# A change to a kernel

A Trainium2 kernel in raw Bass. Each change is traced through the code before it is run; then its result is given, and at the end why.

## The inputs

The reference program's inputs, by name, type and shape:

~~~text
x: float32 [128, 128, 128]
adj: float32 [128, 128, 128]
L0_gnn_W_w: float32 [128, 128]
L0_gnn_W_b: float32 [128]
L0_gnn_a_w: float32 [256]
L0_gnn_a_b: float32 [1]
L0_ffn_ln_w: float32 [128]
L0_ffn_ln_b: float32 [128]
L0_ffn_W: float32 [128, 128]
L0_ffn_b: float32 [128]
L1_gnn_weight: float32 [256, 128]
L1_gnn_bias: float32 [128]
L1_ffn_Wr: float32 [128, 8]
L1_ffn_br: float32 [8]
L1_ffn_ln_g: float32 [8, 128]
L1_ffn_ln_b: float32 [8, 128]
L1_ffn_W1: float32 [8, 128, 512]
L1_ffn_b1: float32 [8, 512]
L1_ffn_W2: float32 [8, 512, 128]
L1_ffn_b2: float32 [8, 128]
~~~

## The kernel

This version passes the check below. Parts that the changes do not touch are left out, as marked.

~~~python
from contextlib import ExitStack
import concourse.bass as bass
from concourse import mybir
F32 = mybir.dt.float32
BF16 = mybir.dt.bfloat16
I32 = mybir.dt.int32
U32 = mybir.dt.uint32
F32R = mybir.dt.float32r
ALU = mybir.AluOpType
ACT = mybir.ActivationFunctionType
AX = mybir.AxisListType
P = 128
EPS = 1e-5
def network(nc, x, adj, W_w, W_b, a_w, a_b, ln_w, ln_b, F_W, F_b, G_w, G_b,
            R_w, R_b, E_g, E_b, E_W1, E_b1, E_W2, E_b2, out):
    B, N, D = x.shape
    assert N == P and D == P
    TILES = 8
    STREAMS = B // TILES
    ITERS = 30
    STEPS = STREAMS * ITERS
    NE = R_w.shape[1]
    H = E_W1.shape[2]
    HC = H // P
    TOKENS = B * N
    SLAB = 256
    SUBS = SLAB // P
    TOKEN, WEIGHT, SCALE, OFFSET = D, D + 1, D + 3, D + 4
    ROW = D + 5
    EXP_F, EXP_E = D, D + 1
    REGION = TOKENS + SLAB
    CHOICE = NE * REGION + SLAB
    SLABS = (TOKENS + NE * (SLAB - 1)) // SLAB
    SLABS += -SLABS % 4
    FAR = 1 << 20
    HELD, RING = 5, 4
    AWAY = STREAMS - HELD - RING
    def adj_slot(s):
        return s if s < HELD else HELD + (s - HELD) % RING
    def late_slot(s):
        return (s - HELD) % HELD
    with ExitStack() as ctx:
        def sb(name, shape, dt=F32):
            return ctx.enter_context(nc.sbuf_tensor(name, shape, dt))
        def sem(name):
            return ctx.enter_context(nc.semaphore(name))
        psum = ctx.enter_context(nc.psum_tensor("psum", [P, 8, 512], F32))
        def banks(first, n):
            return psum[:, first:first + n, :].rearrange("p b (t d) -> p (b t) d", d=D)
        def banks_of(first, width):
            return psum[:, first:first + 2, 0:3 * width].rearrange("p b (t d) -> p b t d", d=width)
        def bank_of(first, width):
            return psum[:, first + 2, 0:2 * width].rearrange("p (t d) -> p t d", d=width)
        ring = [banks(2 * j, 2) for j in range(4)]
        GW, NW = D + 2, D + 2
# ... lines 56 to 58 left out
        psQ, psM = ring[1], ring[2]
        psL = psum[:, 6, 0:TILES * NE].rearrange("p (t e) -> p t e", e=NE)
        psR = psum[:, 7, 0:TILES * 2 * NE].rearrange("p (t e) -> p t e", e=2 * NE)
        resid_all = sb("resid", [P, STREAMS, TILES, D])
        resid = [resid_all[:, s] for s in range(STREAMS)]
        state = [sb(f"state{s}", [P, TILES, ROW]) for s in range(STREAMS)]
        values = [t[:, :, 0:D] for t in state]
        turned_at = nc.sbuf_base
        turned_all = sb("turned", [P, 4, TILES, D])
        turned = [turned_all[:, j] for j in range(4)]
        adjT_all = sb("adjT", [P, HELD + RING, TILES, N])
        adjT = [adjT_all[:, j] for j in range(HELD + RING)]
        w1_parts = [nc.alloc_sbuf_tensor_at(f"w1_parts{j}", [P, 2, H], F32R, offset=turned_at + 4096 * j)
                    for j in range(2)]
        rows_T = [nc.alloc_sbuf_tensor_at(f"rows_T{j}", [P, 2, SLAB], F32R, offset=turned_at + 8192 + 2048 * j)
                  for j in range(2)]
        pair_stats = [sb(f"pair_stats{j}", [P, TILES // 2, 6]) for j in range(4)]
        x1_stats = [sb(f"x1_stats{j}", [P, TILES // 2, 6]) for j in range(4)]
        x_var = [sb(f"x_var{j}", [P, TILES]) for j in range(4)]
# ... lines 78 to 89 left out
        ident = sb("ident", [P, P])
# ... lines 91 to 116 left out
        slab_e = sb("slab_e", [P, 2, SLABS])
        slab_0 = sb("slab_0", [P, 2, SLABS])
        slab_row = sb("slab_row", [P, 2, SLABS], I32)
        slab_exp = sb("slab_exp", [P, 2 * SLABS], I32)
        tokens_out = [sb(f"tokens_out{j}", [P, SUBS], I32) for j in range(4)]
        pad = sb("pad", [P, SUBS, ROW], I32)
        PARAMS = 2 + HC
# ... lines 124 to 128 left out
        bias_mv = [sb(f"bias_mv{j}", [P, 4, P], BF16) for j in range(2)]
        def part(t, first, n):
            return t.rearrange("p t d -> p (t d)")[:, first:first + n]
        def by_tile(v, n):
            return v.rearrange("p (t d) -> p t d", t=n)
        prep_a, prep_b, prep_c = adjT[HELD], adjT[HELD + 1], adjT[HELD + 2]
# ... lines 135 to 151 left out
        before = part(turned[2], 0, SLABS * NE).rearrange("p (j e) -> p j e", e=NE)
        def over_resid(first, n):
            return resid_all[:, first:first + n].rearrange("p s t d -> p (s t d)")
        w1_all = over_resid(0, 4).rearrange("p (e h) -> p e h", e=NE)
        w2_all = over_resid(4, 4).rearrange("p (e c d) -> p e c d", e=NE, c=HC)
        b2_all = over_resid(8, 1).rearrange("p (e d) -> p e d", e=NE)
        rows_in = [by_tile(over_resid(9 + q // 2, 1)[:, 512 * (q % 2):512 * (q % 2) + SUBS * ROW], SUBS) for q in range(4)]
        normed = [by_tile(over_resid(11, 1)[:, SLAB * j:SLAB * (j + 1)], SUBS) for j in range(2)]
        turned_32 = [over_resid(11, 1)[:, SLAB * (2 + j):SLAB * (3 + j)] for j in range(2)]
        hidden = [over_resid(12 + j, 1).rearrange("p (c n) -> p c n", c=HC) for j in range(2)]
        y_out = [by_tile(over_resid(14, 1)[:, SLAB * q:SLAB * (q + 1)], SUBS) for q in range(4)]
        y_sum = [by_tile(over_resid(15, 1)[:, SLAB * j:SLAB * (j + 1)], SUBS) for j in range(2)]
        psX = [psum[:, j, 0:SLAB] for j in range(2)]
        psH = [psum[:, 2 + c, 0:SLAB] for c in range(HC)]
        psY = [by_tile(psum[:, 6 + j, 0:SLAB], SUBS) for j in range(2)]
        sorted_rows = nc.dram_tensor("sorted_rows", (2 * CHOICE, ROW), F32, kind="Internal").ap()
        adjT_dram = nc.dram_tensor("adjT_dram", (AWAY, P, TILES * N), F32, kind="Internal").ap()
# ... lines 169 to 218 left out
        x3_ready = sem("x3_ready")
# ... lines 220 to 234 left out
        scattered = [sem(f"scattered{k}") for k in range(2)]
        total_psum = sem("total_psum")
        table_step = sem("table_step")
        tables_ready = sem("tables_ready")
        pads_in = [sem(f"pads_in{k}") for k in range(2)]
        experts_in = [sem(f"experts_in{j}") for j in range(3)]
        slab_in = [sem(f"slab_in{q}") for q in range(4)]
        rows_normed = sem("rows_normed")
        slab_flip = sem("slab_flip")
        slab_32 = sem("slab_32")
        slab_hi = sem("slab_hi")
        w1_hi = sem("w1_hi")
        w1_split = sem("w1_split")
        slab_turned = sem("slab_turned")
        hidden_psum = sem("hidden_psum")
        hidden_ready = sem("hidden_ready")
        y_psum = sem("y_psum")
        y_biased = sem("y_biased")
        y_ready = sem("y_ready")
        y_stored = [sem(f"y_stored{q}") for q in range(4)]
# ... lines 255 to 257 left out
        A_STEPS, B_STEPS, C_STEPS = 3, 14, 3
        prep_ready = [0]
        block = ctx.enter_context(nc.Block())
        def wide(v, n=D):
            return v.unsqueeze(2).to_broadcast([P, v.shape[1], n])
        def halves(v):
            return v.rearrange("p (i h) -> p i h", h=2)
        def of_stats(t, which):
            return t[:, :, :].rearrange("p i (h e) -> p i h e", h=2)[:, :, :, which]
# ... lines 267 to 282 left out
        SILU_LAG, STATS_LAG, SCALE_LAG, FLIP_LAG, EVAC_LAG = 1, 2, 5, STREAMS - 3, STREAMS - 2
        POOL_TILES = 6
        PEEL_FROM, PEEL_EACH = STREAMS + 2, 3
        PEELED = PEEL_EACH * (GNN0_SLOTS - PEEL_FROM)
        Q_LAG, MIX_LAG, X3_LAG, ROWS_LAG, LOGIT_LAG, HOT_LAG, RANK_LAG, PLACE_LAG = 1, 2, 3, 4, 5, 6, 7, 8
        GNN1_SLOTS = STREAMS + PLACE_LAG
        def in_flight(k, *lags):
            return [k - lag if 0 <= k - lag < STREAMS else None for lag in lags]
        def stages(lags, k, base, peeled, tail):
            for lag in lags:
                j = k - lag
                if tail and j >= 0 or peeled and j < 0:
                    yield None, None
                else:
                    yield base + j, j % STREAMS
        @block.sync
        def _(sp):
            for dst, src in loads:
                sp.dma_start(dst, src).then_inc(weights_in, 16)
            for s in range(STREAMS):
                sp.dma_start(resid[s], xv[s]).then_inc(x_in[s], 16)
                sp.dma_start(values[s], av[s]).then_inc(adj_in[s], 16)
                if s == 0:
                    for dst, src in late_loads:
                        sp.dma_start(dst, src).then_inc(weights_late, 16)
            for j in range(AWAY):
                s = HELD + j
                sp.wait_ge(adjT_ready, s + 1)
                sp.dma_start(adjT_dram[j], adjT[adj_slot(s)].rearrange("p t d -> p (t d)")).then_inc(adj_away[j], 16)
            for j in range(AWAY):
                s = HELD + j
                sp.wait_ge(adj_away[j], 16)
                sp.wait_ge(mix_psum, s - HELD + 1)
                sp.dma_start(adjT[late_slot(s)].rearrange("p t d -> p (t d)"), adjT_dram[j]).then_inc(adj_back[j], 16)
            sp.wait_ge(x3_ready, 4)
            sp.dma_start(w1_all, E_W1.rearrange("e p h -> p e h")).then_inc(experts_in[0], 16)
            sp.wait_ge(x3_ready, 8)
            for e in range(NE):
                sp.dma_start(w2_all[:, e], E_W2[e].rearrange("(c p) d -> p c d", p=P)).then_inc(experts_in[1], 16)
            sp.wait_ge(x3_ready, 9)
            sp.dma_start(b2_all, E_b2.partition_broadcast(P)).then_inc(experts_in[2], 16)
            def fill(k):
                for e in range(NE + 1):
                    if e < NE:
                        c = k * NE + e
                        low = k * CHOICE + e * REGION
                        at = sp.value_load(pad_row[0:1, c:c + 1], min_val=low, max_val=low + TOKENS)
                        dst = sorted_rows[bass.ds(at, SLAB), :]
                    else:
                        dst = sorted_rows[k * CHOICE + NE * REGION:(k + 1) * CHOICE, :]
                    sp.dma_start(dst.rearrange("(t p) d -> p t d", t=SUBS),
                                 pad[:, :, :].bitcast(F32)).then_inc(pads_in[k], 16)
            def load_rows(k, j):
                at = sp.value_load(slab_row[0:1, k, j:j + 1], min_val=k * CHOICE,
                                   max_val=k * CHOICE + NE * REGION)
                sp.dma_start(rows_in[j % 4], sorted_rows[bass.ds(at, SLAB), :].rearrange("(t p) d -> p t d", p=P)
                             ).then_inc(slab_in[j % 4], 16)
            sp.wait_ge(tables_ready, 1)
            for k in range(2):
                fill(k)
            for k in range(2):
                sp.wait_ge(pads_in[k], 16 * (NE + 1))
                sp.wait_ge(scattered[k], 16 * STREAMS * TILES)
                for j in range(SLABS):
                    n = k * SLABS + j
                    if n >= 4:
                        sp.wait_ge(y_ready, n - 3)
                    load_rows(k, j)
            for q in range(4):
                sp.wait_ge(y_stored[q], 16 * SUBS * 2 * SLABS // 4)
        @block.gpsimd
        def _(pool):
            nc.gpsimd.memset(ident[:, :], 0.0).then_inc(pool_step, 1)
            nc.gpsimd.memset(minus_half[:, :], -0.5)
            nc.gpsimd.memset(minus_one[:, :], -1.0)
# ... lines 358 to 378 left out
            def rsqrt(dst, src, done, n):
                nc.gpsimd.tensor_tensor(dst, src, minus_half[:, 0:src.shape[1]], ALU.pow).then_inc(done, 1)
                pool.wait_ge(done, n + 1)
# ... lines 382 to 400 left out
            def iteration(base):
                for s in range(STREAMS):
                    pool.wait_ge(it_var, base + (s + 1))
                    nc.gpsimd.tensor_tensor(it_rstd[s % 8][:, :], it_vars[s % 4][:, :], minus_half[:, 0:TILES],
                                            ALU.pow).then_inc(it_pow, 1)
                    pool.wait_ge(it_pow, base + (s + 1))
                    nc.gpsimd.tensor_tensor(values[s][:, 0:POOL_TILES, :], values[s][:, 0:POOL_TILES, :],
                                            wide(it_rstd[s % 8][:, 0:POOL_TILES]), ALU.mult).then_inc(it_scaled, 1)
# ... lines 409 to 424 left out
            SCATTER_LAG = 6
# ... lines 426 to 469 left out
        def _(dve):
            chain = [0]
            def link(ins):
                chain[0] += 1
                ins.then_inc(prep_v, 1)
                dve.wait_ge(prep_v, chain[0])
# ... lines 476 to 519 left out
            def statistics(dst, src):
                for i in range(TILES // 2):
                    last = nc.vector.bn_stats(dst[:, i, :], src[:, 2 * i:2 * i + 2, :].rearrange("p t d -> p d t"))
                return last
            def variance(dst, src, scale=1.0 / D, offset=EPS):
                return nc.vector.tensor_scalar(halves(dst), of_stats(src, 2), scale, offset, ALU.mult, ALU.add)
# ... lines 526 to 614 left out
            def over_e(v):
                return v.unsqueeze(2).to_broadcast([P, TILES, NE])
            def over_t(v):
                return v.unsqueeze(1).to_broadcast([P, TILES, NE])
# ... lines 619 to 637 left out
            def route_a(s):
                c = s % 4
                linked, at = linker(a_step, s * A_STEPS)
                dve.wait_ge(x3_pow, s + 1)
                dve.wait_ge(logit_psum, s + 1)
                linked(nc.vector.tensor_tensor(logits[c][:, :, :], psL, over_e(row_rstd[c][:, 0, :]), ALU.mult))
                linked(nc.vector.tensor_tensor(logits[c][:, :, :], logits[c][:, :, :], over_t(br_b[:, :]), ALU.add))
                linked(nc.vector.tensor_reduce(edge[c][:, 0, :], logits[c][:, :, :], AX.X, ALU.max))
                assert at[0] == A_STEPS
                nc.vector.tensor_tensor(logits[c][:, :, :], logits[c][:, :, :], over_e(edge[c][:, 0, :]),
                                        ALU.subtract).then_inc(centred_logits, 1)
            def route_b(s):
                c = s % 4
                pr, ed, cd, ht = probs[c][:, :, :], edge[c], cand[:, :, :], hot[c]
                linked, at = linker(b_step, s * B_STEPS)
                dve.wait_ge(exps, s + 1)
                linked(nc.vector.tensor_reduce(ed[:, 1, :], pr, AX.X, ALU.add))
                linked(nc.vector.reciprocal(ed[:, 2, :], ed[:, 1, :]))
                linked(nc.vector.tensor_tensor(pr, pr, over_e(ed[:, 2, :]), ALU.mult))
                for k in range(2):
                    linked(nc.vector.tensor_reduce(ed[:, 3 + k, :], pr, AX.X, ALU.max))
                    linked(nc.vector.tensor_tensor(cd, pr, over_e(ed[:, 3 + k, :]), ALU.is_ge))
                    linked(nc.vector.tensor_tensor(cd, cd, over_t(descend[:, :]), ALU.mult))
                    linked(nc.vector.tensor_reduce(ed[:, 5 + k, :], cd, AX.X, ALU.max))
                    if k == 1:
                        nc.vector.tensor_tensor(ed[:, 7, :], ed[:, 3, :], ed[:, 4, :], ALU.add)
                    last = nc.vector.tensor_tensor(ht[:, :, k, :], over_t(descend[:, :]), over_e(ed[:, 5 + k, :]),
                                                   ALU.is_equal)
                    linked(last)
                    if k == 0:
                        linked(nc.vector.scalar_tensor_tensor(pr, ht[:, :, 0, :], -4.0, pr, ALU.mult, ALU.add))
                assert at[0] == B_STEPS
                nc.vector.reciprocal(ed[:, 1, :], ed[:, 7, :]).then_inc(hot_ready, 1)
                nc.vector.tensor_reduce(taken_new[c][:, :], ht[:, :, :, :].rearrange("p t k e -> p (k e) t"),
                                        AX.X, ALU.add)
# ... lines 673 to 699 left out
                    route_b(b)
                if a is not None:
                    route_a(a)
            table_at = [0]
            def table(ins):
                table_at[0] += 1
                ins.then_inc(table_step, 1)
                dve.wait_ge(table_step, table_at[0])
# ... lines 708 to 720 left out
            for k in range(2):
# ... lines 722 to 733 left out
                last = nc.vector.tensor_scalar(slab_exp[:, k * SLABS:(k + 1) * SLABS], slab_e[:, k, :], float(NE - 1),
                                               None, ALU.min)
            last.then_inc(tables_ready, 1)
            dve.wait_ge(tables_ready, 1)
            dve.wait_ge(experts_in[0], 16)
            dve.wait_ge(experts_in[2], 16)
            def expert_of(n):
                return dve.value_load(slab_exp[0:1, bass.ds(n, 1)], min_val=0, max_val=NE - 1)
            def normalize(j, q, b):
                rows = rows_in[q]
                dve.wait_ge(slab_in[q], j * 4 + 16)
                for t in range(SUBS):
                    last = nc.vector.tensor_scalar(normed[b][:, t, :], rows[:, t, 0:D], rows[:, t, SCALE:SCALE + 1],
                                                   rows[:, t, OFFSET:OFFSET + 1], ALU.mult, ALU.subtract)
                last.then_inc(rows_normed, 1)
            def split_weights(n, e, b, first):
                if not first:
                    dve.wait_ge(hidden_psum, (n - 1) * HC)
                dve.wait_ge(tables_ready, 1)
                w1 = w1_all[:, bass.ds(e, 1), :].rearrange("p o h -> p (o h)")
                nc.vector.tensor_copy(w1_parts[b][:, 0, :], w1).then_inc(w1_hi, 1)
                dve.wait_ge(w1_hi, n + 1)
                nc.vector.tensor_tensor(w1_parts[b][:, 1, :], w1, w1_parts[b][:, 0, :].bitcast(F32),
                                        ALU.subtract).then_inc(w1_split, 1)
            def split_rows(n, b):
                dve.wait_ge(slab_32, n + 1)
                nc.vector.tensor_copy(rows_T[b][:, 0, :], turned_32[b]).then_inc(slab_hi, 1)
                dve.wait_ge(slab_hi, n + 1)
                nc.vector.tensor_tensor(rows_T[b][:, 1, :], turned_32[b], rows_T[b][:, 0, :].bitcast(F32),
                                        ALU.subtract).then_inc(slab_turned, 1)
            def finish(j, n, q, e, again, k):
                rows = rows_in[q]
                dve.wait_ge(y_psum, n + 1)
                nc.vector.tensor_tensor(y_sum[q % 2], psY[q % 2], b2_all[:, bass.ds(e, 1), :].to_broadcast(
                    [P, SUBS, D]), ALU.add).then_inc(y_biased, 1)
                if again:
                    dve.wait_ge(y_stored[q], j * (4 * SUBS))
                nc.vector.tensor_copy(tokens_out[q][:, :], rows[:, :, TOKEN].bitcast(I32))
                dve.wait_ge(y_biased, n + 1)
                for t in range(SUBS):
                    weight = rows[:, t, WEIGHT + k:WEIGHT + k + 1]
                    if k == 0:
                        last = nc.vector.scalar_tensor_tensor(y_out[q][:, t, :], y_sum[q % 2][:, t, :], weight,
                                                              rows[:, t, 0:D], ALU.mult, ALU.add)
                    else:
                        last = nc.vector.tensor_scalar(y_out[q][:, t, :], y_sum[q % 2][:, t, :], weight, None, ALU.mult)
                last.then_inc(y_ready, 1)
            def step(j, q, k=0, back=True, again=True, early=False, left=4):
                if back:
                    m = j + (q - 2)
                    finish(j if q >= 2 else j - 4, m, (q - 2) % 4, expert_of(m), again, k)
                if left > 1:
                    m = j + (q + 1)
                    split_weights(m, expert_of(m), (q + 1) % 2, early)
                if left > 2:
                    normalize(j if q < 2 else j + 4, (q + 2) % 4, q % 2)
                if left > 1:
                    split_rows(j + (q + 1), (q + 1) % 2)
            LAST = 2 * SLABS - 4
            normalize(0, 0, 0)
            normalize(0, 1, 1)
            split_weights(0, expert_of(0), 0, True)
            split_rows(0, 0)
            for q in range(4):
                step(0, q, back=q >= 2, again=False, early=q == 0)
            for q in range(4):
                step(4, q, again=q >= 2)
            with dve.Fori(8, SLABS, 4) as j:
                for q in range(4):
                    step(j, q)
            for q in range(4):
                step(SLABS, q, k=int(q >= 2))
            with dve.Fori(SLABS + 4, LAST, 4) as j:
                for q in range(4):
                    step(j, q, k=1)
            for q in range(4):
                step(LAST, q, k=1, left=4 - q)
            for q in range(2, 4):
                finish(LAST, LAST + q, q, expert_of(LAST + q), True, 1)
        @block.scalar
        def _(act):
            def iteration(base, peeled=False, tail=False, slots=range(STREAMS)):
                for k in slots:
                    (n, s), (l, v) = stages([EVAC_LAG, SILU_LAG], k, base, peeled, tail)
                    if n is not None:
                        act.wait_ge(it_flip, n + 1)
                        nc.scalar.copy(turned[s % 4], ring[s % 4]).then_inc(it_turned, 1)
                    if peeled:
                        if k >= 4:
                            act.wait_ge(state_read, k - 3)
                        nc.scalar.activation(turned[k % 4], values[k], ACT.Tanh).then_inc(tanh_done, 1)
                    elif not tail:
                        act.wait_ge(product, base + (k - STREAMS + 1))
                        nc.scalar.activation(values[k], ring[k % 4], ACT.Tanh).then_inc(tanh_done, 1)
                    if l is not None:
                        act.wait_ge(state_read, l + 1)
                        nc.scalar.activation(values[v], values[v], ACT.Silu).then_inc(silu_done, 1)
# ... lines 831 to 870 left out
            for k in range(GNN1_SLOTS):
                a, b, f, e = in_flight(k, 0, Q_LAG, ROWS_LAG, HOT_LAG)
                if e is not None:
                    act.wait_ge(centred_logits, e + 1)
                    nc.scalar.activation(probs[e % 4][:, :, :], logits[e % 4][:, :, :], ACT.Exp).then_inc(exps, 1)
                if a is not None:
                    act.wait_ge(x2_flip, a + 1)
                    if a >= 3:
                        act.wait_ge(mix_psum, a - 2)
                    nc.scalar.copy(turned[a % 3], psF).then_inc(x2_turned, 1)
                if b is not None:
                    act.wait_ge(q_psum, b + 1)
                    nc.scalar.copy(values[b], psQ).then_inc(q_copied, 1)
                if f is not None:
                    act.wait_ge(r_flip, f + 1)
                    if f >= 1:
                        act.wait_ge(logit_psum, f)
                    nc.scalar.copy(turned[3], psF).then_inc(r_turned, 1)
            def expert_of(n):
                return act.value_load(slab_exp[0:1, bass.ds(n, 1)], min_val=0, max_val=NE - 1)
            def param(e, c):
                return params[:, bass.ds(e, 1), c:c + 1].rearrange("p o c -> p (o c)")
            def gelus(n, e, b):
                for c in range(HC):
                    act.wait_ge(hidden_psum, n * HC + (c + 1))
                    act.wait_ge(tables_ready, 1)
                    nc.scalar.activation(hidden[b][:, c, :], psH[c], ACT.Gelu, bias=param(e, 2 + c)
                                         ).then_inc(hidden_ready, 1)
            def turn(n, e, b):
                act.wait_ge(slab_flip, n + 1)
                act.wait_ge(tables_ready, 1)
                nc.scalar.activation(turned_32[b], psX[b], ACT.Identity, bias=param(e, 1), scale=param(e, 0)
                                     ).then_inc(slab_32, 1)
            def experts(j, end=False):
                for q in range(4):
                    gelus(j + q, expert_of(j + q), q % 2)
                    if not (end and q == 3):
                        turn(j + (q + 1), expert_of(j + (q + 1)), (q + 1) % 2)
            act.wait_ge(tables_ready, 1)
            turn(0, expert_of(0), 0)
            with act.Fori(0, 2 * SLABS - 4, 4) as j:
                experts(j)
            experts(2 * SLABS - 4, end=True)
        @block.tensor
        def _(pe):
            pe.wait_ge(consts_ready, 1)
# ... lines 917 to 921 left out
            nc.tensor.matmul(ring[1][:, 0, 8:10], wb_wide, cols_in[:, 0:2], start=True, stop=True)
            nc.tensor.matmul(ring[2][:, 0:2, :], mean_mat, wl[:, 2:4, :], start=True, stop=True).then_inc(prep_t, 1)
            pe.wait_ge(weights_late, 16 * len(late_loads))
            pe.wait_ge(prep_v, 5)
            nc.tensor.matmul(ring[2][:, 4, 0:NE], mean_mat, wr[:, :], start=True, stop=True)
            nc.tensor.matmul(ring[3][:, 0, :], lnb_wide, w_ffn_plain, start=True, stop=True).then_inc(prep_t, 1)
            nc.tensor.transpose(ring[1][:, 4, 0:(2 + HC) * NE], params_rows,
                                ident[0:(2 + HC) * NE, 0:(2 + HC) * NE]).then_inc(prep_t, 1)
            pe.wait_ge(prep_v, prep_ready[0])
            def flip(dst, src):
                for t in range(TILES):
                    last = nc.tensor.transpose(dst[:, t, :], src[:, t, :], ident[:, :])
                return last
# ... lines 935 to 980 left out
            def iteration(base, peeled=False, tail=False):
                for k in range(STREAMS):
                    (n, s), (m, r) = stages([FLIP_LAG, EVAC_LAG], k, base, peeled, tail)
                    if n is not None:
                        pe.wait_ge(it_scaled, n + 1)
                        pe.wait_ge(it_scaled_v, n + 1)
                        if tail and k >= 1:
                            pe.wait_ge(x2_ready, k)
                        else:
                            pe.wait_ge(state_read, n + (FLIP_LAG))
                        flip(ring[s % 4], values[s]).then_inc(it_flip, 1)
                    if m is not None:
                        pe.wait_ge(it_turned, m + 1)
                        rows(ring[r % 4], [(lambda t: turned[r % 4][:, t, :], lambda t: w_ffn[:, :])], bias=0
                             ).then_inc(product, 1)
# ... lines 996 to 1000 left out
            for k in range(GNN1_SLOTS):
# ... lines 1002 to 1046 left out
                if h is not None:
# ... lines 1048 to 1057 left out
                    nc.tensor.matmul(psR, ones_bf[:, :],
                                     taken_bf[:, :].unsqueeze(1).to_broadcast([P, TILES, 2 * NE]),
                                     start=False, stop=True, skip_group_check=True).then_inc(rank_psum, 1)
            pe.wait_ge(slots_ready, STREAMS)
            nc.tensor.matmul(psum[:, 0, 0:2 * NE], ones_bf[:, :], taken_bf[:, :], start=True,
                             stop=True).then_inc(total_psum, 1)
            pe.wait_ge(tables_ready, 1)
            def expert_of(n):
                return pe.value_load(slab_exp[0:1, bass.ds(n, 1)], min_val=0, max_val=NE - 1)
            def turn(n, b):
                pe.wait_ge(rows_normed, n + 1)
                for t in range(SUBS):
                    last = nc.tensor.transpose(psX[b][:, t * P:(t + 1) * P], normed[b][:, t, :], ident[:, :])
                last.then_inc(slab_flip, 1)
            def first_product(n, b, peeled):
                pe.wait_ge(w1_split, n + 1)
                pe.wait_ge(slab_turned, n + 1)
                for c in range(HC):
                    if not peeled:
                        pe.wait_ge(hidden_ready, (n - 1) * HC + (c + 1))
                    for m, (w, x) in enumerate(((0, 0), (0, 1), (1, 0))):
                        last = nc.tensor.matmul(psH[c], w1_parts[b][:, w, c * P:(c + 1) * P],
                                                rows_T[b][:, x, :], start=m == 0, stop=m == 2)
                    last.then_inc(hidden_psum, 1)
            def second_product(n, b, e, peeled):
                pe.wait_ge(hidden_ready, n * HC + HC)
                if not peeled:
                    pe.wait_ge(y_biased, n - 1)
                for t in range(SUBS):
                    for c in range(HC):
                        last = nc.tensor.matmul(psY[b][:, t, :], hidden[b][:, c, t * P:(t + 1) * P],
                                                w2_all[:, bass.ds(e, 1), c, :].rearrange("p o d -> p (o d)"),
                                                start=c == 0, stop=c == HC - 1, skip_group_check=True)
                last.then_inc(y_psum, 1)
            def experts(j, first=False, end=False):
                for q in range(4):
                    n = j + q
                    first_product(n, q % 2, first and q == 0)
                    if not (end and q == 3):
                        turn(j + (q + 1), (q + 1) % 2)
                    if not (first and q == 0):
                        second_product(j + (q - 1), (q - 1) % 2, expert_of(j + (q - 1)), first and q < 3)
            turn(0, 0)
            pe.wait_ge(experts_in[1], 16 * NE)
            experts(0, first=True)
            with pe.Fori(4, 2 * SLABS - 4, 4) as j:
                experts(j)
            experts(2 * SLABS - 4, end=True)
            second_product(2 * SLABS - 1, 1, expert_of(2 * SLABS - 1), False)
_INS = ["x", "adj", "L0_gnn_W_w", "L0_gnn_W_b", "L0_gnn_a_w", "L0_gnn_a_b", "L0_ffn_ln_w", "L0_ffn_ln_b",
        "L0_ffn_W", "L0_ffn_b", "L1_gnn_weight", "L1_gnn_bias", "L1_ffn_Wr", "L1_ffn_br", "L1_ffn_ln_g", "L1_ffn_ln_b", "L1_ffn_W1",
        "L1_ffn_b1", "L1_ffn_W2", "L1_ffn_b2"]
_OUTS = [((128, 128, 128), "float32")]
def kernel(**inputs):
# ... lines 1112 to 1117 left out
    for name in _INS:
        a = _np.ascontiguousarray(inputs[name])
        arrays[f"in_{name}_dram"] = a
        args.append(nc.dram_tensor(f"in_{name}_dram", a.shape, _mybir.dt.from_np(a.dtype), kind="ExternalInput").ap())
    for i, (shape, dtype) in enumerate(_OUTS):
        dt = _mybir.dt.from_np(_np.dtype(dtype))
        args.append(nc.dram_tensor(f"out_{i}_dram", shape, dt, kind="ExternalOutput").ap())
# ... lines 1125 to 1129 left out
~~~

## The check

Each version is built for the chip and then run in the instruction-level simulator with its race detector on. The run must end, and the outputs must be finite and agree with the reference within bounds. A version can fail by a data race, a semaphore race, a deadlock, NaN or inf, wrong values, a read of memory that it has not written, or a refusal by the build. The simulator fills memory that was never written with NaN and refuses most reads of bytes that still belong to an earlier tile.

## Change 1, to the kernel above

~~~diff
--- before.py
+++ after.py
@@ -59,19 +59,22 @@
         psQ, psM = ring[1], ring[2]
         psL = psum[:, 6, 0:TILES * NE].rearrange("p (t e) -> p t e", e=NE)
         psR = psum[:, 7, 0:TILES * 2 * NE].rearrange("p (t e) -> p t e", e=2 * NE)
+        resid_at = -(-nc.sbuf_base // 32) * 32
         resid_all = sb("resid", [P, STREAMS, TILES, D])
         resid = [resid_all[:, s] for s in range(STREAMS)]
         state = [sb(f"state{s}", [P, TILES, ROW]) for s in range(STREAMS)]
         values = [t[:, :, 0:D] for t in state]
-        turned_at = nc.sbuf_base
+        turned_at = -(-nc.sbuf_base // 32) * 32
         turned_all = sb("turned", [P, 4, TILES, D])
         turned = [turned_all[:, j] for j in range(4)]
+        adjT_at = -(-nc.sbuf_base // 32) * 32
         adjT_all = sb("adjT", [P, HELD + RING, TILES, N])
         adjT = [adjT_all[:, j] for j in range(HELD + RING)]
-        w1_parts = [nc.alloc_sbuf_tensor_at(f"w1_parts{j}", [P, 2, H], F32R, offset=turned_at + 4096 * j)
-                    for j in range(2)]
-        rows_T = [nc.alloc_sbuf_tensor_at(f"rows_T{j}", [P, 2, SLAB], F32R, offset=turned_at + 8192 + 2048 * j)
-                  for j in range(2)]
+        rows_T = [nc.alloc_sbuf_tensor_at(f"rows_T{j}", [P, 2, SLAB], F32R, offset=turned_at + 2048 * j)
+                  for j in range(4)]
+        w1_parts = [nc.alloc_sbuf_tensor_at(f"w1_parts{j}", [P, 2, H], F32R, offset=adjT_at + 4096 * j)
+                    for j in range(4)]
+        w1_split = nc.alloc_sbuf_tensor_at("w1_split", [P, 2, NE, H], F32R, offset=resid_at)
         pair_stats = [sb(f"pair_stats{j}", [P, TILES // 2, 6]) for j in range(4)]
         x1_stats = [sb(f"x1_stats{j}", [P, TILES // 2, 6]) for j in range(4)]
         x_var = [sb(f"x_var{j}", [P, TILES]) for j in range(4)]
@@ -117,7 +120,7 @@
         slab_e = sb("slab_e", [P, 2, SLABS])
         slab_0 = sb("slab_0", [P, 2, SLABS])
         slab_row = sb("slab_row", [P, 2, SLABS], I32)
-        slab_exp = sb("slab_exp", [P, 2 * SLABS], I32)
+        slab_exp = sb("slab_exp", [P, 2 * SLABS + 16], I32)
         tokens_out = [sb(f"tokens_out{j}", [P, SUBS], I32) for j in range(4)]
         pad = sb("pad", [P, SUBS, ROW], I32)
         PARAMS = 2 + HC
@@ -153,14 +156,16 @@
         def over_resid(first, n):
             return resid_all[:, first:first + n].rearrange("p s t d -> p (s t d)")
         w1_all = over_resid(0, 4).rearrange("p (e h) -> p e h", e=NE)
-        w2_all = over_resid(4, 4).rearrange("p (e c d) -> p e c d", e=NE, c=HC)
-        b2_all = over_resid(8, 1).rearrange("p (e d) -> p e d", e=NE)
-        rows_in = [by_tile(over_resid(9 + q // 2, 1)[:, 512 * (q % 2):512 * (q % 2) + SUBS * ROW], SUBS) for q in range(4)]
-        normed = [by_tile(over_resid(11, 1)[:, SLAB * j:SLAB * (j + 1)], SUBS) for j in range(2)]
-        turned_32 = [over_resid(11, 1)[:, SLAB * (2 + j):SLAB * (3 + j)] for j in range(2)]
-        hidden = [over_resid(12 + j, 1).rearrange("p (c n) -> p c n", c=HC) for j in range(2)]
-        y_out = [by_tile(over_resid(14, 1)[:, SLAB * q:SLAB * (q + 1)], SUBS) for q in range(4)]
-        y_sum = [by_tile(over_resid(15, 1)[:, SLAB * j:SLAB * (j + 1)], SUBS) for j in range(2)]
+        w2_all = over_resid(8, 4).rearrange("p (e c d) -> p e c d", e=NE, c=HC)
+        b2_all = over_resid(12, 1).rearrange("p (e d) -> p e d", e=NE)
+        rows_in = [by_tile(over_resid(13, 3)[:, SUBS * ROW * q:SUBS * ROW * (q + 1)], SUBS) for q in range(8)]
+        def over_adjT(first, n):
+            return adjT_all[:, 4:HELD + RING].rearrange("p s t d -> p (s t d)")[:, first:first + n]
+        hidden = [over_adjT(1024 * j, 1024).rearrange("p (c n) -> p c n", c=HC) for j in range(2)]
+        y_out = [by_tile(over_adjT(2048 + SLAB * q, SLAB), SUBS) for q in range(4)]
+        normed = [by_tile(over_adjT(3072 + SLAB * j, SLAB), SUBS) for j in range(2)]
+        turned_32 = [over_adjT(3584 + SLAB * j, SLAB) for j in range(2)]
+        y_sum = [by_tile(over_adjT(4096 + SLAB * j, SLAB), SUBS) for j in range(2)]
         psX = [psum[:, j, 0:SLAB] for j in range(2)]
         psH = [psum[:, 2 + c, 0:SLAB] for c in range(HC)]
         psY = [by_tile(psum[:, 6 + j, 0:SLAB], SUBS) for j in range(2)]
@@ -238,13 +243,14 @@
         tables_ready = sem("tables_ready")
         pads_in = [sem(f"pads_in{k}") for k in range(2)]
         experts_in = [sem(f"experts_in{j}") for j in range(3)]
-        slab_in = [sem(f"slab_in{q}") for q in range(4)]
+        slab_in = [sem(f"slab_in{q}") for q in range(8)]
+        w1_in = [sem(f"w1_in{q}") for q in range(4)]
         rows_normed = sem("rows_normed")
         slab_flip = sem("slab_flip")
         slab_32 = sem("slab_32")
         slab_hi = sem("slab_hi")
-        w1_hi = sem("w1_hi")
-        w1_split = sem("w1_split")
+        w1_rounded = sem("w1_rounded")
+        w1_left = sem("w1_left")
         slab_turned = sem("slab_turned")
         hidden_psum = sem("hidden_psum")
         hidden_ready = sem("hidden_ready")
@@ -286,6 +292,7 @@
         PEELED = PEEL_EACH * (GNN0_SLOTS - PEEL_FROM)
         Q_LAG, MIX_LAG, X3_LAG, ROWS_LAG, LOGIT_LAG, HOT_LAG, RANK_LAG, PLACE_LAG = 1, 2, 3, 4, 5, 6, 7, 8
         GNN1_SLOTS = STREAMS + PLACE_LAG
+        ROUND_FROM, LEFT_FROM = STREAMS, STREAMS + 2
         def in_flight(k, *lags):
             return [k - lag if 0 <= k - lag < STREAMS else None for lag in lags]
         def stages(lags, k, base, peeled, tail):
@@ -316,10 +323,10 @@
                 sp.dma_start(adjT[late_slot(s)].rearrange("p t d -> p (t d)"), adjT_dram[j]).then_inc(adj_back[j], 16)
             sp.wait_ge(x3_ready, 4)
             sp.dma_start(w1_all, E_W1.rearrange("e p h -> p e h")).then_inc(experts_in[0], 16)
-            sp.wait_ge(x3_ready, 8)
+            sp.wait_ge(x3_ready, 12)
             for e in range(NE):
                 sp.dma_start(w2_all[:, e], E_W2[e].rearrange("(c p) d -> p c d", p=P)).then_inc(experts_in[1], 16)
-            sp.wait_ge(x3_ready, 9)
+            sp.wait_ge(x3_ready, 13)
             sp.dma_start(b2_all, E_b2.partition_broadcast(P)).then_inc(experts_in[2], 16)
             def fill(k):
                 for e in range(NE + 1):
@@ -332,22 +339,38 @@
                         dst = sorted_rows[k * CHOICE + NE * REGION:(k + 1) * CHOICE, :]
                     sp.dma_start(dst.rearrange("(t p) d -> p t d", t=SUBS),
                                  pad[:, :, :].bitcast(F32)).then_inc(pads_in[k], 16)
-            def load_rows(k, j):
+            def load_rows(n):
+                k, j = n // SLABS, n % SLABS
+                if j == 0:
+                    sp.wait_ge(pads_in[k], 16 * (NE + 1))
+                    sp.wait_ge(scattered[k], 16 * STREAMS * TILES)
+                if n >= 8:
+                    sp.wait_ge(y_ready, n - 7)
                 at = sp.value_load(slab_row[0:1, k, j:j + 1], min_val=k * CHOICE,
                                    max_val=k * CHOICE + NE * REGION)
-                sp.dma_start(rows_in[j % 4], sorted_rows[bass.ds(at, SLAB), :].rearrange("(t p) d -> p t d", p=P)
-                             ).then_inc(slab_in[j % 4], 16)
+                sp.dma_start(rows_in[n % 8], sorted_rows[bass.ds(at, SLAB), :].rearrange("(t p) d -> p t d", p=P)
+                             ).then_inc(slab_in[n % 8], 16)
+            def load_weights(n):
+                e = sp.value_load(slab_exp[0:1, n:n + 1], min_val=0, max_val=NE - 1)
+                if n >= 4:
+                    sp.wait_ge(hidden_psum, (n - 3) * HC)
+                sp.dma_start(w1_parts[n % 4][:, :, :].bitcast(F32),
+                             w1_split[:, :, bass.ds(e, 1), :].bitcast(F32).rearrange("p w o h -> p w (o h)")
+                             ).then_inc(w1_in[n % 4], 16)
+            AHEAD = 3
             sp.wait_ge(tables_ready, 1)
+            sp.wait_ge(w1_left, NE // 2)
             for k in range(2):
                 fill(k)
-            for k in range(2):
-                sp.wait_ge(pads_in[k], 16 * (NE + 1))
-                sp.wait_ge(scattered[k], 16 * STREAMS * TILES)
-                for j in range(SLABS):
-                    n = k * SLABS + j
-                    if n >= 4:
-                        sp.wait_ge(y_ready, n - 3)
-                    load_rows(k, j)
+            for n in range(4):
+                load_weights(n)
+            for n in range(AHEAD):
+                load_rows(n)
+            for n in range(2 * SLABS):
+                if n >= 4:
+                    load_weights(n)
+                if n + AHEAD < 2 * SLABS:
+                    load_rows(n + AHEAD)
             for q in range(4):
                 sp.wait_ge(y_stored[q], 16 * SUBS * 2 * SLABS // 4)
         @block.gpsimd
@@ -700,6 +723,12 @@
                     route_b(b)
                 if a is not None:
                     route_a(a)
+                if 0 <= k - LEFT_FROM < NE // 2:
+                    e = 2 * (k - LEFT_FROM)
+                    dve.wait_ge(w1_rounded, k - LEFT_FROM + 1)
+                    nc.vector.tensor_tensor(w1_split[:, 0, e:e + 2, :], w1_all[:, e:e + 2, :],
+                                            w1_split[:, 1, e:e + 2, :].bitcast(F32), ALU.subtract
+                                            ).then_inc(w1_left, 1)
             table_at = [0]
             def table(ins):
                 table_at[0] += 1
@@ -735,81 +764,62 @@
                                                None, ALU.min)
             last.then_inc(tables_ready, 1)
             dve.wait_ge(tables_ready, 1)
-            dve.wait_ge(experts_in[0], 16)
             dve.wait_ge(experts_in[2], 16)
             def expert_of(n):
                 return dve.value_load(slab_exp[0:1, bass.ds(n, 1)], min_val=0, max_val=NE - 1)
-            def normalize(j, q, b):
-                rows = rows_in[q]
-                dve.wait_ge(slab_in[q], j * 4 + 16)
+            def normalize(j, o):
+                rows = rows_in[o % 8]
+                dve.wait_ge(slab_in[o % 8], j * 2 + 16 * (o // 8 + 1))
                 for t in range(SUBS):
-                    last = nc.vector.tensor_scalar(normed[b][:, t, :], rows[:, t, 0:D], rows[:, t, SCALE:SCALE + 1],
+                    last = nc.vector.tensor_scalar(normed[o % 2][:, t, :], rows[:, t, 0:D], rows[:, t, SCALE:SCALE + 1],
                                                    rows[:, t, OFFSET:OFFSET + 1], ALU.mult, ALU.subtract)
                 last.then_inc(rows_normed, 1)
-            def split_weights(n, e, b, first):
-                if not first:
-                    dve.wait_ge(hidden_psum, (n - 1) * HC)
-                dve.wait_ge(tables_ready, 1)
-                w1 = w1_all[:, bass.ds(e, 1), :].rearrange("p o h -> p (o h)")
-                nc.vector.tensor_copy(w1_parts[b][:, 0, :], w1).then_inc(w1_hi, 1)
-                dve.wait_ge(w1_hi, n + 1)
-                nc.vector.tensor_tensor(w1_parts[b][:, 1, :], w1, w1_parts[b][:, 0, :].bitcast(F32),
-                                        ALU.subtract).then_inc(w1_split, 1)
-            def split_rows(n, b):
-                dve.wait_ge(slab_32, n + 1)
-                nc.vector.tensor_copy(rows_T[b][:, 0, :], turned_32[b]).then_inc(slab_hi, 1)
-                dve.wait_ge(slab_hi, n + 1)
-                nc.vector.tensor_tensor(rows_T[b][:, 1, :], turned_32[b], rows_T[b][:, 0, :].bitcast(F32),
+            def split_rows(j, o):
+                dve.wait_ge(slab_32, j + (o + 1))
+                nc.vector.tensor_copy(rows_T[o % 4][:, 0, :], turned_32[o % 2]).then_inc(slab_hi, 1)
+                dve.wait_ge(slab_hi, j + (o + 1))
+                nc.vector.tensor_tensor(rows_T[o % 4][:, 1, :], turned_32[o % 2], rows_T[o % 4][:, 0, :].bitcast(F32),
                                         ALU.subtract).then_inc(slab_turned, 1)
-            def finish(j, n, q, e, again, k):
-                rows = rows_in[q]
-                dve.wait_ge(y_psum, n + 1)
-                nc.vector.tensor_tensor(y_sum[q % 2], psY[q % 2], b2_all[:, bass.ds(e, 1), :].to_broadcast(
+            def finish(j, o, k, again=True):
+                rows, out_at, at = rows_in[o % 8], y_out[o % 4], y_sum[o % 2]
+                e = expert_of(j + o)
+                dve.wait_ge(y_psum, j + (o + 1))
+                nc.vector.tensor_tensor(at, psY[o % 2], b2_all[:, bass.ds(e, 1), :].to_broadcast(
                     [P, SUBS, D]), ALU.add).then_inc(y_biased, 1)
                 if again:
-                    dve.wait_ge(y_stored[q], j * (4 * SUBS))
-                nc.vector.tensor_copy(tokens_out[q][:, :], rows[:, :, TOKEN].bitcast(I32))
-                dve.wait_ge(y_biased, n + 1)
+                    dve.wait_ge(y_stored[o % 4], j * (4 * SUBS) + 16 * SUBS * (o // 4))
+                nc.vector.tensor_copy(tokens_out[o % 4][:, :], rows[:, :, TOKEN].bitcast(I32))
+                dve.wait_ge(y_biased, j + (o + 1))
                 for t in range(SUBS):
                     weight = rows[:, t, WEIGHT + k:WEIGHT + k + 1]
                     if k == 0:
-                        last = nc.vector.scalar_tensor_tensor(y_out[q][:, t, :], y_sum[q % 2][:, t, :], weight,
+                        last = nc.vector.scalar_tensor_tensor(out_at[:, t, :], at[:, t, :], weight,
                                                               rows[:, t, 0:D], ALU.mult, ALU.add)
                     else:
-                        last = nc.vector.tensor_scalar(y_out[q][:, t, :], y_sum[q % 2][:, t, :], weight, None, ALU.mult)
+                        last = nc.vector.tensor_scalar(out_at[:, t, :], at[:, t, :], weight, None, ALU.mult)
                 last.then_inc(y_ready, 1)
-            def step(j, q, k=0, back=True, again=True, early=False, left=4):
-                if back:
-                    m = j + (q - 2)
-                    finish(j if q >= 2 else j - 4, m, (q - 2) % 4, expert_of(m), again, k)
-                if left > 1:
-                    m = j + (q + 1)
-                    split_weights(m, expert_of(m), (q + 1) % 2, early)
-                if left > 2:
-                    normalize(j if q < 2 else j + 4, (q + 2) % 4, q % 2)
-                if left > 1:
-                    split_rows(j + (q + 1), (q + 1) % 2)
-            LAST = 2 * SLABS - 4
-            normalize(0, 0, 0)
-            normalize(0, 1, 1)
-            split_weights(0, expert_of(0), 0, True)
-            split_rows(0, 0)
-            for q in range(4):
-                step(0, q, back=q >= 2, again=False, early=q == 0)
-            for q in range(4):
-                step(4, q, again=q >= 2)
-            with dve.Fori(8, SLABS, 4) as j:
-                for q in range(4):
-                    step(j, q)
-            for q in range(4):
-                step(SLABS, q, k=int(q >= 2))
-            with dve.Fori(SLABS + 4, LAST, 4) as j:
-                for q in range(4):
-                    step(j, q, k=1)
-            for q in range(4):
-                step(LAST, q, k=1, left=4 - q)
-            for q in range(2, 4):
-                finish(LAST, LAST + q, q, expert_of(LAST + q), True, 1)
+            def experts(j, k, first=False, end=False, turn_over=False):
+                for o in range(8):
+                    if not first or o >= 2:
+                        finish(j, o - 2, 0 if turn_over and o < 2 else k, not first or o >= 6)
+                    if not end or o < 5:
+                        normalize(j, o + 3)
+                    if not end or o < 6:
+                        split_rows(j, o + 2)
+            LAST = 2 * SLABS - 8
+            for n in range(3):
+                normalize(0, n)
+            for n in range(2):
+                split_rows(0, n)
+            experts(0, 0, first=True)
+            with dve.Fori(8, SLABS, 8) as j:
+                experts(j, 0)
+            experts(SLABS, 1, turn_over=True)
+            with dve.Fori(SLABS + 8, LAST, 8) as j:
+                experts(j, 1)
+            experts(LAST, 1, end=True)
+            for o in range(6, 8):
+                finish(LAST, o, 1)
         @block.scalar
         def _(act):
             def iteration(base, peeled=False, tail=False, slots=range(STREAMS)):
@@ -886,6 +896,12 @@
                     if f >= 1:
                         act.wait_ge(logit_psum, f)
                     nc.scalar.copy(turned[3], psF).then_inc(r_turned, 1)
+                if 0 <= k - ROUND_FROM < NE // 2:
+                    e = 2 * (k - ROUND_FROM)
+                    if e == 0:
+                        act.wait_ge(experts_in[0], 16)
+                        act.wait_ge(x3_ready, 8)
+                    nc.scalar.copy(w1_split[:, 1, e:e + 2, :], w1_all[:, e:e + 2, :]).then_inc(w1_rounded, 1)
             def expert_of(n):
                 return act.value_load(slab_exp[0:1, bass.ds(n, 1)], min_val=0, max_val=NE - 1)
             def param(e, c):
@@ -901,16 +917,18 @@
                 act.wait_ge(tables_ready, 1)
                 nc.scalar.activation(turned_32[b], psX[b], ACT.Identity, bias=param(e, 1), scale=param(e, 0)
                                      ).then_inc(slab_32, 1)
+            ACT_SLABS = 12
             def experts(j, end=False):
-                for q in range(4):
-                    gelus(j + q, expert_of(j + q), q % 2)
-                    if not (end and q == 3):
-                        turn(j + (q + 1), expert_of(j + (q + 1)), (q + 1) % 2)
+                for o in range(ACT_SLABS):
+                    gelus(j + o, expert_of(j + o), o % 2)
+                    if not end or o < ACT_SLABS - 2:
+                        turn(j + (o + 2), expert_of(j + (o + 2)), o % 2)
             act.wait_ge(tables_ready, 1)
-            turn(0, expert_of(0), 0)
-            with act.Fori(0, 2 * SLABS - 4, 4) as j:
+            for n in range(2):
+                turn(n, expert_of(n), n)
+            with act.Fori(0, 2 * SLABS - ACT_SLABS, ACT_SLABS) as j:
                 experts(j)
-            experts(2 * SLABS - 4, end=True)
+            experts(2 * SLABS - ACT_SLABS, end=True)
         @block.tensor
         def _(pe):
             pe.wait_ge(consts_ready, 1)
@@ -1064,46 +1082,48 @@
             pe.wait_ge(tables_ready, 1)
             def expert_of(n):
                 return pe.value_load(slab_exp[0:1, bass.ds(n, 1)], min_val=0, max_val=NE - 1)
-            def turn(n, b):
-                pe.wait_ge(rows_normed, n + 1)
+            def turn(j, o):
+                pe.wait_ge(rows_normed, j + (o + 1))
                 for t in range(SUBS):
-                    last = nc.tensor.transpose(psX[b][:, t * P:(t + 1) * P], normed[b][:, t, :], ident[:, :])
+                    last = nc.tensor.transpose(psX[o % 2][:, t * P:(t + 1) * P], normed[o % 2][:, t, :], ident[:, :])
                 last.then_inc(slab_flip, 1)
-            def first_product(n, b, peeled):
-                pe.wait_ge(w1_split, n + 1)
-                pe.wait_ge(slab_turned, n + 1)
+            def first_product(j, o, first):
+                w1, x = w1_parts[o % 4], rows_T[o % 4]
+                pe.wait_ge(w1_in[o % 4], j * 4 + 16 * (o // 4 + 1))
+                pe.wait_ge(slab_turned, j + (o + 1))
                 for c in range(HC):
-                    if not peeled:
-                        pe.wait_ge(hidden_ready, (n - 1) * HC + (c + 1))
-                    for m, (w, x) in enumerate(((0, 0), (0, 1), (1, 0))):
-                        last = nc.tensor.matmul(psH[c], w1_parts[b][:, w, c * P:(c + 1) * P],
-                                                rows_T[b][:, x, :], start=m == 0, stop=m == 2)
+                    if not first:
+                        pe.wait_ge(hidden_ready, j * HC + ((o - 1) * HC + c + 1))
+                    for m, (w, r) in enumerate(((1, 0), (1, 1), (0, 0))):
+                        last = nc.tensor.matmul(psH[c], w1[:, w, c * P:(c + 1) * P], x[:, r, :],
+                                                start=m == 0, stop=m == 2)
                     last.then_inc(hidden_psum, 1)
-            def second_product(n, b, e, peeled):
-                pe.wait_ge(hidden_ready, n * HC + HC)
-                if not peeled:
-                    pe.wait_ge(y_biased, n - 1)
+            def second_product(j, o, e, first):
+                pe.wait_ge(hidden_ready, j * HC + (o * HC + HC))
+                if not first:
+                    pe.wait_ge(y_biased, j + (o - 1))
                 for t in range(SUBS):
                     for c in range(HC):
-                        last = nc.tensor.matmul(psY[b][:, t, :], hidden[b][:, c, t * P:(t + 1) * P],
+                        last = nc.tensor.matmul(psY[o % 2][:, t, :], hidden[o % 2][:, c, t * P:(t + 1) * P],
                                                 w2_all[:, bass.ds(e, 1), c, :].rearrange("p o d -> p (o d)"),
                                                 start=c == 0, stop=c == HC - 1, skip_group_check=True)
                 last.then_inc(y_psum, 1)
             def experts(j, first=False, end=False):
-                for q in range(4):
-                    n = j + q
-                    first_product(n, q % 2, first and q == 0)
-                    if not (end and q == 3):
-                        turn(j + (q + 1), (q + 1) % 2)
-                    if not (first and q == 0):
-                        second_product(j + (q - 1), (q - 1) % 2, expert_of(j + (q - 1)), first and q < 3)
-            turn(0, 0)
+                for o in range(8):
+                    first_product(j, o, first and o == 0)
+                    if not end or o < 6:
+                        turn(j, o + 2)
+                    if not first or o >= 1:
+                        second_product(j, o - 1, expert_of(j + (o - 1)), first and o < 3)
+            LAST = 2 * SLABS - 8
+            for n in range(2):
+                turn(0, n)
             pe.wait_ge(experts_in[1], 16 * NE)
             experts(0, first=True)
-            with pe.Fori(4, 2 * SLABS - 4, 4) as j:
+            with pe.Fori(8, LAST, 8) as j:
                 experts(j)
-            experts(2 * SLABS - 4, end=True)
-            second_product(2 * SLABS - 1, 1, expert_of(2 * SLABS - 1), False)
+            experts(LAST, end=True)
+            second_product(LAST, 7, expert_of(LAST + 7), False)
 _INS = ["x", "adj", "L0_gnn_W_w", "L0_gnn_W_b", "L0_gnn_a_w", "L0_gnn_a_b", "L0_ffn_ln_w", "L0_ffn_ln_b",
         "L0_ffn_W", "L0_ffn_b", "L1_gnn_weight", "L1_gnn_bias", "L1_ffn_Wr", "L1_ffn_br", "L1_ffn_ln_g", "L1_ffn_ln_b", "L1_ffn_W1",
         "L1_ffn_b1", "L1_ffn_W2", "L1_ffn_b2"]
~~~

### Trace

1. Hunks in order.
- Aliases: `resid_at`, `turned_at`, `adjT_at` rounded up to 32. `rows_T` becomes 4 buffers over `turned`, `w1_parts` becomes 4 over `adjT`, and `w1_split` becomes a tensor over `resid`.
- `slab_exp` gains 16 columns.
- Expert buffers move: `w2_all`, `b2_all` and 8 `rows_in` over `resid`; `hidden`, `y_out`, `normed` (2), `turned_32` (2), `y_sum` over `adjT`.
- Semaphores: 8 `slab_in`, 4 `w1_in`, `w1_rounded`, `w1_left`; the semaphores `w1_hi` and `w1_split` go.
- SP: x3 thresholds 12 and 13; `load_rows(n)` and `load_weights(n)` are interleaved.
- DVE: subtraction inside the GNN1 slots; `split_weights` removed; steps in groups of 8.
- ACT: rounding copies at slots 16 to 19; groups of 12; `turn` two ahead.
- PE: `turn` two ahead, groups of 8, weights waited for through `w1_in`.

2. Sizes. `w1_all` fills 4 streams of 1024 elements and `b2_all` fills one, so NE=8, H=512, HC=4. SLABS = 18424//256 = 71, rounded to 72, giving 144 slabs. `w1_split` is 2*8*512*4 = 32768 bytes, which is resid streams 0 to 7. Its half 0 lies exactly on `w1_all`; half 1 lies on streams 4 to 7. `w2_all` takes 8 to 11, `b2_all` 12, and `rows_in` 8*266 = 2128 of the 3072 elements in 13 to 15. `rows_T` takes 8192 of the 16384 bytes of `turned`. `w1_parts` takes adjT slots 0 to 3, and `over_adjT` reaches 4608 of 5120 elements. Nothing overlaps apart from the intended half 0. SBUF growth is tiny.

3. Is the weight split ordered? ACT waits for `experts_in[0]` at 16 and `x3_ready` at 8, then writes half 1 for experts 0 and 1 at k=16, through 6 and 7 at k=19. DVE at k=18 waits for `w1_rounded` at 1, at k=21 for 4. It subtracts in place with identical addresses for `w1_all` and half 0, after ACT has read that pair. Half 0 is therefore the remainder and half 1 the rounded part, and PE uses (1,0), (1,1), (0,0): rounded by rounded, rounded by remainder, remainder by rounded. That agrees with the old three products.

4. Could the new waits form a cycle in the slots? ACT at slot 19 needs `centred_logits` 14, and stream 13 has LOGIT_LAG 5, so that belongs to slot 18. DVE first needs the rounding copy of ACT's slot 19 at slot 21. `x3_ready` 8 belongs to a stream far behind slot 16. The printed lines show no cycle.

5. SP weights: it waits for `w1_left` at 4, all pairs. `load_weights(4)` waits for `hidden_psum` at 4, the end of slab 0, before refilling `w1_parts[0]`; n=143 waits for 560, the end of slab 139. PE waits `j * 4 + 16 * (o // 4 + 1)`: slab 0 gives 16, slab 12 (j=8, o=4) gives 64, its fourth use. Both agree. Both sides of the DMA are bitcast to F32, so no cast arises on an HWDGE queue.

6. SP rows: `load_rows(8)` waits for `y_ready` 1, so slab 0 is finished with `rows_in[0]`. The wait `j * 2 + 16 * (o // 8 + 1)` for slab 11 (j=0, o=11) or (j=8, o=3) gives 32 both ways. SP loads rows 0 to 2 before the steady loop, which is enough for the three DVE preambles. SP does not stall them.

7. PSUM and the other double buffers. PE's `turn` of slab n+2 reuses `psX[n % 2]` after `first_product(n)`, which waited for `slab_turned` n+1, hence ACT's read ended; this also releases `turned_32`. `rows_T[n % 4]` is rewritten after `finish` of slab n-4, whose `y_psum` follows that slab's first product. `hidden` is rewritten only after `hidden_psum` of slab n+2, issued behind `second_product(n)`; the Trainium skill states that matmuls start and complete in program order. `psY` is guarded by `y_biased` j+o-1. These hold.

8. `normed`, with two buffers: does every rewrite follow PE's transposes? In the steady group, step o runs `finish(o-2)`, `normalize(o+3)`, `split_rows(o+2)`. `normalize` of slab 3 (o=0) writes `normed[1]`, last read by the transposes of slab 1. Before it, `split_rows(0, 1)` waited for `slab_32` at 2, which ACT raises after `slab_flip` 2. At o=1, slab 4 writes `normed[0]` after `split_rows` of slab 2. A middle trip, j=8 and o=0, writes slab 11 after `split_rows` of slab 9 from the previous group. All these are covered.

9. The preamble is different: `for n in range(3): normalize(0, n)` comes before `for n in range(2): split_rows(0, n)`. Trip n=0 writes `normed[0]` and raises `rows_normed` to 1; n=1 writes `normed[1]`, to 2; n=2 writes `normed[2 % 2]`, which is `normed[0]` again, to 3. Is there a wait before that third write? The body of `normalize` holds only `dve.wait_ge(slab_in[o % 8], ...)`, here `slab_in[2]` at 16. SP raises that once the row DMA lands, having waited for pads, scatters and earlier weights, none of which follows the transposes of slab 0.

10. The reader: PE `turn(0, 0)` waits for `rows_normed` at 1 and transposes `normed[0][:, t, :]` for t=0 and 1. Its completion is `slab_flip` 1, seen by ACT, and DVE sees it only through `slab_32` in `split_rows(0, 0)`, which stands after the third `normalize`. Could AHEAD=3 close it? No: SP issues all three loads without waiting for any PE result. So the DVE write of slab 2 and the PE read of slab 0 touch the same 1024 bytes per partition with nothing between them. The old preamble ran `normalize` only for 0 and 1 before `split_rows(0, 0)`, and slab 2 came behind `slab_32`. If DVE runs ahead, slab 0's transposes take slab 2's rows as well.

11. Remaining counts. DVE groups: 0, loop 8 to 64, 72, loop 80 to 128, 136, then the last two finishes: 144. PE: 0, loop 8 to 128, 136. ACT: loop 0 to 120, then 132. `y_stored` for o=-2, j=8 is 64-32 = 32, one earlier use of slot 2. These are consistent. The store on GPSIMD is left out and cannot be checked.

12. Weighing: the unordered pair in step 10 exists on every schedule, since no semaphore path joins the transposes of slab 0 to the third `normalize`. Nothing earlier in the printed lines stops the run. The expected first failure is the race detector reporting the `normed[0]` write by DVE against the PE transposes; wrong values would be only a possible consequence.

Verdict before the run: it fails with a data race (chance of passing: 4 in 100).

### Result

The version failed with a data race.

~~~text
RaceCondition: Single-core race (core 0)
WRITE(adjT) without proper synchronization with prior op READ(adjT) which is PE instruction #10155, but this WRITE is only synchronized with PE instructions through #10154.
Prior Instruction I-16289 :  PE Matmult wait:S[rows_normed]>=1 out=[dt.float32@psum_set:[[4096, 128], [1, 128]]] in=[dt.float32@ident_set:[[128, 128], [1, 128]], dt.float32@adjT_set+7168:[[9216, 128], [1, 128]]] start_tensor_calc=True stop_tensor_calc=True is_transpose=True tile_size=(128, 128) tile_position=(0, 0) 
Current Instruction I-9704 : DVE TensorScalarPtr wait:S[slab_in2]>=16 out=[dt.float32@adjT_set+7168:[[9216, 128], [1, 128]]] in=[dt.float32@resid_set+13844:[[16384, 128], [1, 128]], dt.float32@resid_set+13975:[[16384, 128], [1, 1]], dt.float32@resid_set+13976:[[16384, 128], [1, 1]]] op0=AluOpType.mult reverse0=False op1=AluOpType.subtract reverse1=False apply_transpose=False is_tensor_scalar_addr=False is_scalar_tensor_tensor=False is_tensor_tensor_scan=False negate_second_output=False 
~~~

## Trying a fix

Steps 9 and 10 found it: the DVE write I-9704, waiting only for `slab_in2` at 16, hits `adjT_set+7168`, `normed[0]`, which PE transpose I-16289 reads. The third preamble `normalize` needs a preceding `slab_32` wait; moving it behind `split_rows` supplies that without another buffer.

~~~diff
--- before.py
+++ after.py
@@ -808,8 +808,9 @@
                         split_rows(j, o + 2)
             LAST = 2 * SLABS - 8
-            for n in range(3):
+            for n in range(2):
                 normalize(0, n)
             for n in range(2):
                 split_rows(0, n)
+            normalize(0, 2)
             experts(0, 0, first=True)
             with dve.Fori(8, SLABS, 8) as j:
~~~

`split_rows(0, 0)` waits for `slab_32` 1, which follows `slab_flip` 1 and so both transposes of slab 0. No cycle arises: PE and ACT turn slabs 0 and 1 in their own preambles, needing only `rows_normed` 2. Slab 2 is wanted later, after the first product of slab 0. Every count keeps its value. The remaining risk is a second fault hidden behind the early stop, perhaps at the left-out store. Chance of passing: 85 in 100.

The patched version passed the check.

The run confirms a cure in the simulator; the patched version was not run on a chip. Slab 2's `normalize` also waits for `slab_32` 2, more than its own buffer needs. The forecast's "needing only `rows_normed` 2" is too narrow: ACT's `turn` also waits for `slab_flip` and `tables_ready`. For slabs 0 and 1 neither depends on slab 2's `normalize`, so there is still no cycle. The prefetch and buffer counts stay.

## Why change 1 failed

A buffer that another engine reads may be rewritten only after that reader's completion has reached the writer, directly or through a third engine; the message reports a breach of that rule. Before the change, `normalize` ran only for slabs 0 and 1 ahead of the first `split_rows`, whose `slab_32` wait protected `normed[0]`; the change put slab 2's `normalize` ahead of that wait. A chip can be harmed: the Trainium skill's overview calls unsynchronized access by parallel engines a real hazard, so slab 0 could be transposed from slab 2's rows.

The trace in hindsight. The verdict was right, and by the reported cause. Steps 9 and 10 decided it.

Step 6 has one slip: "for slab 11 (j=0, o=11)". The largest argument is `normalize(j, o + 3)` with o=7, so 10; slab 11 is reached as j=8, o=3, and its value 32 stands.

Step 10 says too much with "without waiting for any PE result": SP has earlier passed `sp.wait_ge(mix_psum, s - HELD + 1)`, and the message itself shows DVE ordered behind PE through #10154. What SP does not wait for before those loads is slab 0's transposes or anything after them, so the step's conclusion stands.

Step 4 rests partly on left-out slot code for where `route_a` is called, and step 11 says the store is unseen. The patched version's pass leaves no simulator failure on the new weight split, the semaphore counts or the slot waits; it shows nothing about the chip.

To carry over. When a prologue is lengthened to prefetch further ahead, count its writes per buffer: with two buffers used in turn, the third write needs a wait that is met only after another engine's read of the first write is done, even where the steady loop already has that wait.
